# A change to a kernel

A Trainium2 kernel in raw Bass. Each change is traced through the code before it is run; then its result is given, and at the end why.

## The kernel

This version passes the check below. Parts that the changes do not touch are left out, as marked.

~~~python
import concourse.bass as bass
from concourse import mybir
# ... lines 3 to 8 stand in the diff
ACT = mybir.ActivationFunctionType
AX = mybir.AxisListType
N = 1875
E = 60000
D = 256
P = 128
NT = -(-N // P)
NP = NT * P
NLAST = N - (NT - 1) * P
H = 4
HD = D // H
R8 = 8
R2 = 2
GR = 4
EP = GR * P * P
TILES = -(-E // P)
WIN = 16
WINS = -(-N // WIN)
NW = WINS * WIN
STEPS = E // P + WINS
SH = NT
KW = WIN * SH
PAD_DST = 2047
# ... lines 32 to 40 stand in the diff
HEAD = 2
GRPS = (STEPS - HEAD) // FR
assert HEAD + GRPS * FR == STEPS and GRPS % 2 == 1
# ... lines 44 to 46 left out
A_SLO, A_KEY, A_DJ, A_IDX, A_WS, A_WI, A_IOT = (STEPS * i for i in range(7))
A_SEL = 7 * STEPS
A_F = A_SEL + GR * STEPS
A_SUM = A_F + 4 * Q
A_DG = A_SUM + H * STEPS
A_OH = A_DG + Q
A_EV = A_OH + 2 * (P // 2 + KW)
A_BIG = A_EV + 2 * KW
# ... lines 55 to 62 stand in the diff
A_FL = A_BA + H * Q
A_ROW = A_FL + 4 * Q
A_FB = A_BIG
A_WOH = A_FB + FR * D
A_ACC = A_WOH + 4 * 64
A_X = 0
A_XT = A_X + 2 * NP
A_B1 = A_XT + 2 * NP
A_B2 = A_B1 + NT * (D + 2 * H)
A_CH = A_B2 + 2 * NP
# ... lines 73 to 87 stand in the diff
        al_t = nc.dram_tensor("al_table", (NP, H), F32).ap()
        AR = sb("arena", [P, A_END], F32)
        ADJ = sb("adjacency", [P, R2, NW * SH], U16)
        ident = sb("ident", [P, P], F32)
        ones = sb("ones", [P, P], F32)
        ones16 = sb("ones16", [P, P], F16)
        iota128 = sb("iota128", [P, P], F16)
        iota480 = sb("iota480", [P, R2 * KW], F16)
        iota16 = sb("iota16", [P, WIN], F32)
# ... lines 97 to 106 stand in the diff
        RS = sb("ln_rstd", [P, NT], F32)
        RC = sb("recip_count", [P, NT], F32)
        E3 = sb("edge_ends", [P, 2, NT], I32)
        S3 = sb("scores3", [P, 3, NT * H], F32)
        SC16 = sb("edge_cols", [P, 2, H * GR], F32)
        NXT = sb("next_tile", [P, GR, 4], I32)
        FLG = sb("unsorted_flag", [P, 1], I32)
        FLF = sb("unsorted_count", [P, 3], F32)
        RD = sb("lane_ends", [P, 2, GR * H], F32)
        PS = [ctx.enter_context(nc.psum_tensor(f"bank{i}", [P, 512], F32)) for i in range(8)]
        def ar(off, *dims, dt=None):
            n = 1
            for d in dims:
                n *= d
            v = AR[:, off:off + n]
            if len(dims) == 2:
                v = v.rearrange("p (a b) -> p a b", b=dims[1])
            elif len(dims) == 3:
                v = v.rearrange("p (a b c) -> p a b c", b=dims[1], c=dims[2])
            return v
        EARLY = ADJ[:, :, :].rearrange("p r k -> p (r k)").bitcast(F32)
        RL = EARLY[:, 0:4 * Q].bitcast(I32)
        RLv = RL.rearrange("p (n f) -> p n f", f=4)
        LI = EARLY[:, 4 * Q:5 * Q].bitcast(I32)
        LJ = EARLY[:, 5 * Q:6 * Q].bitcast(I32)
        IDd = EARLY[:, 6 * Q:7 * Q]
        IDm = EARLY[:, 7 * Q:8 * Q]
        AT = EARLY[:, 8 * Q:8 * Q + 4 * Q * 2].rearrange("p (a n) -> p a n", a=2)
        TMP = EARLY[:, 16 * Q:20 * Q]
        VL = EARLY[:, 20 * Q:20 * Q + 128].rearrange("p (k n) -> p k n", k=2)
        ELS = EARLY[:, 21 * Q:21 * Q + NT * 64].rearrange("p (t n) -> p t n", n=64)
# ... lines 138 to 151 left out
        SLO, KEY, DJ, IDX, WS, IOT = (ar(o, STEPS) for o in (A_SLO, A_KEY, A_DJ, A_IDX, A_WS, A_IOT))
        WI = ar(A_WI, STEPS).bitcast(I32)
        SEL = ar(A_SEL, GR, STEPS)
        Fl = ar(A_F, 4, Q)
# ... lines 156 to 169 stand in the diff
        FB = ar(A_FB, FR, D)
        WOH = ar(A_WOH, 4, 64)
        ACC = ar(A_ACC, WINS, 64)
        ACCf = ar(A_ACC, WINS * 64)
        ALSf = ar(A_SUM, STEPS * H)
        X, XT = ar(A_X, NT, D), ar(A_XT, 2, NP)
# ... lines 176 to 192 left out
        GT = ar(A_B1, 6, CN)
        CC, HN, X1, X2 = ar(A_B1 + 6 * CN, 2, CN), ar(A_B1 + 8 * CN, 2, CN), ar(A_B1 + 10 * CN, CN), ar(A_B1 + 11 * CN, CN)
        names = """ld_rec ld_w0 ld_xt ld_at ld_e3 consts fields idx_mm idx_ev vl_done tab_mm tab_ev tab_st
# ... lines 196 to 210 stand in the diff
            sp.dma_start(RL.rearrange("p (g n) -> p g n", g=GR),
                         rec[0:EP, :].rearrange("(g t e) f -> t g (e f)", g=GR, t=P)).then_inc(s["ld_rec"], 16)
            sp.dma_start(NXT[:, :, :], rec[P:P + EP, :].rearrange("(g t e) f -> t g e f", g=GR, t=P)[:, :, 0, :])\
              .then_inc(s["ld_rec"], 16)
            sp.dma_start(W0, w0.rearrange("(k p) n -> p k n", k=2)).then_inc(s["ld_w0"], 16)
            sp.dma_start(AT[:, 0, :], a0l.broadcast_to([P, R8 * D])).then_inc(s["ld_at"], 16)
            sp.dma_start(AT[:, 1, :], a0r.broadcast_to([P, R8 * D])).then_inc(s["ld_at"], 16)
            sp.dma_start(XT0, xT.rearrange("(k p) n -> p k n", k=2)).then_inc(s["ld_xt"], 16)
            sp.dma_start(E3[:, :, :], edge0).then_inc(s["ld_e3"], 16)
            sp.dma_start(BC[:, 0:20], cols).then_inc(s["ld_bc"], 16)
            sp.wait_ge(s["flag_ready"], 1)
            unsorted = sp.value_load(FLG[0:1, 0:1], min_val=0, max_val=EP)
# ... lines 223 to 235 stand in the diff
            sp.dma_start(X[0:NLAST, NT - 1, :], x[(NT - 1) * P:N, :]).then_inc(s["ld_x"], 16)
            for r in range(R2):
                sp.dma_start(WREL[:, :, r, :], wrel[r, :, :].rearrange("(k p) n -> p k n", k=2)).then_inc(s["ld_wt1"], 16)
            sp.dma_start(WIH, wih.rearrange("(k p) n -> p k n", k=2)).then_inc(s["ld_wt1"], 16)
            sp.dma_start(W1s, w1.rearrange("(k p) n -> p k n", k=2)).then_inc(s["ld_wt1"], 16)
            sp.dma_start(W2s, w2).then_inc(s["ld_wt1"], 16)
            sp.dma_start(W3s, w3).then_inc(s["ld_wt1"], 16)
            for i, b in enumerate((brow[0:1, :], brow[1:2, :], b3)):
                sp.dma_start(BROW[0:1, i, :], b).then_inc(s["ld_wt1"], 16)
# ... lines 245 to 261 left out
        def _(pool):
# ... lines 263 to 278 left out
            with pool.If(unsorted >= 1):
                g.memset(TRI, 1.0).then_inc(s["srt_t"], 1)
                g.memset(TRIT, 1.0).then_inc(s["srt_t"], 1)
                pool.wait_ge(s["srt_t"], 2)
                g.affine_select(out=TRI, in_=TRI, compare_op=ALU.is_gt, fill=0.0, base=0,
                                pattern=[[-1, P]], channel_multiplier=1)
                g.affine_select(out=TRIT, in_=TRIT, compare_op=ALU.is_gt, fill=0.0, base=0,
                                pattern=[[1, P]], channel_multiplier=-1).then_inc(s["srt_tv"], 1)
                with pool.Fori(0, NTL) as i:
                    pool.wait_ge(s["srt_e"], i + 1)
                    pool.sem_inc(s["pool_gate"], 1)
                    g.indirect_dma_start(out=sorted_t, out_offset=bass.IndirectOffsetOnAxis(ap=POS, axis=0),
                                         in_=RS4, in_offset=None).then_inc(s["srt_put"], 16)
# ... lines 292 to 325 stand in the diff
            last = NGB - 1
# ... lines 327 to 364 stand in the diff
                if c:
                    pool.wait_ge(s["cnt_acc"], c)
                if c == 0:
# ... lines 368 to 372 left out
            for t in range(NT):
                g.indirect_dma_start(out=AG3[:, t, :], out_offset=None, in_=al_t,
                                     in_offset=bass.IndirectOffsetOnAxis(ap=E3[:, 0, t:t + 1], axis=0)).then_inc(s["g3"], 16)
                g.indirect_dma_start(out=G3[:, t, :], out_offset=None, in_=xt_t,
                                     in_offset=bass.IndirectOffsetOnAxis(ap=E3[:, 1, t:t + 1], axis=0)).then_inc(s["g3"], 16)
        @block.scalar
        def _(act):
            a = nc.scalar
            for i in range(NT * 4):
                act.wait_ge(s["feat_mm"], i + 1)
# ... lines 383 to 388 stand in the diff
                act.wait_ge(s["a_mm"], k + 1)
                a_evac(k)
            with act.Fori(0, STEPS // 2 - 1) as i:
                for k in range(2):
# ... lines 393 to 414 stand in the diff
            def xt_evac(n):
                for q in range(4):
                    act.wait_ge(s["xt_mm"], 8 * n + 2 * q + 1)
                    w = min(512, NP - 512 * q)
                    a.activation(XT[:, 0, 512 * q:512 * q + w], PS[2 * q][:, 0:w], ACT.Copy).then_inc(s["xt_eva"], 1)
            ln_sqrt(1)
            xt_evac(0)
            act.wait_ge(s["ld_bc"], 16)
# ... lines 423 to 475 left out
        def _(dve):
            v = nc.vector
            chain = [0]
            def link(ins):
                chain[0] += 1
                ins.then_inc(s["dve_link"], 1)
                dve.wait_ge(s["dve_link"], chain[0])
# ... lines 483 to 490 left out
                v.tensor_copy(DT[:, 0:1], FLF[:, 0:1]).then_inc(s["srt_a"], 1)
# ... lines 492 to 503 left out
                    v.tensor_scalar(HI16, iota16[:, :], DHI[:, bass.ds(i, 1)], None, ALU.is_equal).then_inc(s["srt_oh"], 1)
                    dve.wait_ge(s["srt_hist"], i + 1)
                    v.tensor_tensor(CUR, CUR, PS[3][:, 0:16], ALU.add).then_inc(s["srt_add"], 1)
                    dve.wait_ge(s["srt_add"], i + 1)
                v.tensor_copy(TOT, CUR).then_inc(s["srt_pmm"], 1)
# ... lines 509 to 522 left out
                    v.tensor_scalar(DGc, ident[:, :], DT[:, col], None, ALU.mult).then_inc(s["srt_oh"], 1)
                    dve.wait_ge(s["srt_b"], i + 1)
                    v.tensor_copy(OLT, PS[2][:, 0:P]).then_inc(s["srt_c"], 1)
                    v.tensor_scalar(JNK, PS[1][:, 0:P], DT[:, col], None, ALU.is_equal).then_inc(s["srt_link"], 1)
                    dve.wait_ge(s["srt_link"], i * K + (base + 1))
                    v.tensor_tensor(JNK, JNK, TRI, ALU.mult).then_inc(s["srt_link"], 1)
# ... lines 529 to 531 left out
                    v.tensor_tensor(JNK4[:, 0:16], PS[0][:, 0:16], HI16, ALU.mult).then_inc(s["srt_link"], 1)
                    dve.wait_ge(s["srt_link"], i * K + (base + 3))
                    v.tensor_reduce(RNK[:, 1:2], JNK4[:, 0:16], AX.X, ALU.add).then_inc(s["srt_add"], 1)
                    dve.wait_ge(s["srt_add"], i * 2 + (NTL + 1))
                    v.tensor_copy(RS4, RT[:, bass.ds(i * 4, 4)])
                    v.tensor_tensor(POS, RNK[:, 0:1], RNK[:, 1:2], ALU.add).then_inc(s["srt_e"], 1)
                    v.tensor_tensor(CUR, CUR, PS[3][:, 0:16], ALU.add).then_inc(s["srt_add"], 1)
# ... lines 539 to 546 left out
            v.tensor_reduce(FLF[:, 0:1], LIf.rearrange("p g e -> p (g e)"), AX.X, ALU.add).then_inc(s["flag_cmp"], 1)
            dve.wait_ge(s["flag_mm"], 1)
            v.tensor_copy(FLG[:, 0:1], PS[0][:, 0:1]).then_inc(s["flag_ready"], 1)
            dve.wait_ge(s["flag_ready"], 1)
            unsorted = dve.value_load(FLG[0:1, 0:1], min_val=0, max_val=EP)
            with dve.If(unsorted >= 1):
                sort_records()
            v.tensor_single_scalar(LI, RLv[:, :, 0], P - 1, ALU.bitwise_and)
            link(v.tensor_single_scalar(LJ, RLv[:, :, 0], 7, ALU.arith_shift_right))
# ... lines 556 to 568 stand in the diff
                for k in range(2):
                    link(v.tensor_tensor(TMP, W0[:, k, :], AT[:, lr, :], ALU.mult))
                    ins = v.tensor_reduce(VL[:, k, 32 * lr:32 * lr + 32], TMP.rearrange("p (r d) -> p r d", d=HD),
                                          AX.X, ALU.add)
                    ins.then_inc(s["vl_done"], 1)
                    dve.wait_ge(s["vl_done"], 2 * lr + k + 1)
            dve.wait_ge(s["consts"], 1)
            for g in range(GR):
# ... lines 577 to 584 stand in the diff
            CMP = TMP[:, 0:STEPS // 2 + 1].bitcast(F16)[:, 0:STEPS]
            v.tensor_scalar(CMP, IOT, cnt[:, 1:2], None, ALU.is_ge).then_inc(s["cmp_done"], 1)
            dve.wait_ge(s["ws_mm"], 1)
# ... lines 588 to 593 left out
            last.then_inc(s["sel_ready"], 1)
            dve.wait_ge(s["fld_mm"], 1)
            v.tensor_copy(SLO[:, 0:512], PS[4][:, :])
            v.tensor_copy(SLO[:, 512:STEPS], PS[5][:, 0:STEPS - 512]).then_inc(s["fld_ev"], 1)
            dve.wait_ge(s["fld_mm"], 2)
            v.scalar_tensor_tensor(DJ[:, 0:512], WS[:, 0:512], -float(WIN), PS[6][:, :], ALU.mult, ALU.add)
            v.scalar_tensor_tensor(DJ[:, 512:STEPS], WS[:, 512:STEPS], -float(WIN), PS[7][:, 0:STEPS - 512], ALU.mult, ALU.add)\
             .then_inc(s["fld_ev"], 1)
            dve.wait_ge(s["fld_ev"], 2)
            link(v.tensor_scalar(TMP[:, 0:STEPS], DJ, 0.0, 1e6, ALU.is_lt, ALU.mult))
            link(v.tensor_scalar(TMP[:, 1024:1024 + STEPS], DJ, float(WIN - 1), 1e6, ALU.is_gt, ALU.mult))
            link(v.tensor_tensor(KEY, TMP[:, 0:STEPS], TMP[:, 1024:1024 + STEPS], ALU.add))
            link(v.scalar_tensor_tensor(KEY, DJ, float(SH), KEY, ALU.mult, ALU.add))
# ... lines 607 to 616 stand in the diff
                v.tensor_scalar(OHK[k], iota480[:, :], KEY[:, col], None, ALU.is_equal).then_inc(s["a_oh"], 1)
            def add_step(k, step):
                w = dve.value_load(WI[0:1, bass.ds(step, 1)], min_val=0, max_val=WINS - 1)
                dst = ADJ[:, :, bass.ds(w * KW, KW)]
                v.tensor_tensor(dst, dst, EV[k], ALU.add).then_inc(s["a_add"], 1)
            dve.wait_ge(s["steps_done"], 1)
# ... lines 623 to 631 left out
            for k in range(2):
                dve.wait_ge(s["a_ev"], STEPS - 1 + k)
                dve.wait_ge(s["a_add"], STEPS - 1 + k)
                w = dve.value_load(WI[0:1, STEPS - 2 + k:STEPS - 1 + k], min_val=0, max_val=WINS - 1)
# ... lines 636 to 645 stand in the diff
                link(v.memset(f, 0.0))
            v.tensor_tensor(same[:, :, 1:P], DST[:, :, 1:P], DST[:, :, 0:P - 1], ALU.is_equal)
            link(v.tensor_tensor(sameb[:, :, 0:P - 1], DST[:, :, 0:P - 1], DST[:, :, 1:P], ALU.is_equal))
# ... lines 649 to 662 left out
            def seg_scan(dst, op, mx, back, n):
# ... lines 664 to 685 left out
                src = CR[:, 1:Q] if back else CR[:, 0:Q - 1]
                to = cont[:, 0:Q - 1] if back else cont[:, 1:Q]
                if mx:
                    link(v.tensor_scalar(D1R_[:, 1:Q], lk1, -1.0, BIG, ALU.add, ALU.mult))
                    v.tensor_tensor(to, src, D1R_[:, 1:Q], ALU.add).then_inc(s["cin_ready"], 1)
                else:
                    v.tensor_tensor(to, src, lk1, ALU.mult).then_inc(s["cin_ready"], 1)
                edge = S.rearrange("p h (g e) -> p h g e", g=GR)[:, :, :, e0]
                keep = SC16[:, 0, :].rearrange("p (h g) -> p h g", h=H)
                link(v.tensor_copy(keep, edge))
                dve.wait_ge(s["cin_mm"], n)
                carry = PS[5][:, 0:GR * H].rearrange("p (g h) -> p h g", h=H)
# ... lines 698 to 704 stand in the diff
            link(v.tensor_tensor(flat(FA), flat(FA), flat(BA), ALU.max))
            v.tensor_tensor(flat(S), flat(S), flat(FA), ALU.subtract).then_inc(s["exp_ready"], 1)
            dve.wait_ge(s["exp_done"], 1)
# ... lines 708 to 712 left out
            v.tensor_tensor(flat(S), flat(S), flat(FA), ALU.mult).then_inc(s["alpha_ready"], 1)
# ... lines 714 to 727 left out
                v.tensor_tensor(dst, dst, PS[bank][:, 0:64], ALU.add).then_inc(s["l_acc"], 1)
# ... lines 729 to 762 left out
                v.tensor_tensor(X[:, t, :], X[:, t, :], PS[t % 4][:, 0:D], ALU.add).then_inc(s["ht_add"], 1)
# ... lines 764 to 772 left out
                v.tensor_scalar(MV[:, :, 1], MV[:, :, 1], EPS, None, ALU.add).then_inc(s["var_ready"], 1)
# ... lines 774 to 885 left out
        def _(pe):
            mm = nc.tensor.matmul
            tr = nc.tensor.transpose
# ... lines 889 to 893 left out
            with pe.If(unsorted >= 1):
# ... lines 895 to 901 left out
                pe.wait_ge(s["srt_pmm"], 1)
                pe.wait_ge(s["srt_tv"], 1)
                mm(PS[1][:, 0:16], ones[:, :], CUR, start=True, stop=True)
                mm(PS[2][:, 0:16], TRIT, CUR, start=True, stop=True).then_inc(s["srt_pre"], 1)
                with pe.Fori(0, NTL) as i:
                    pe.wait_ge(s["srt_oh"], i + (NTL + 1))
                    mm(PS[1][:, 0:P], ones[:, :], DGc, start=True, stop=True)
                    tr(PS[2][:, 0:P], OL, ident[:, :])
                    mm(PS[3][:, 0:16], OL, HI16, start=True, stop=True).then_inc(s["srt_b"], 1)
# ... lines 911 to 946 stand in the diff
                for k in range(2):
# ... lines 948 to 953 stand in the diff
                mm(PS[6 + k][:, 0:R2 * KW], OHS[k], OHK[k], start=True, stop=True).then_inc(s["a_mm"], 1)
            with pe.Fori(0, STEPS // 2 - 1) as i:
                for k in range(2):
# ... lines 957 to 966 stand in the diff
                for g in range(GR):
                    ins = tr(PS[4 + j][0:H, P * g:P * (g + 1)], RD[:, j, H * g:H * (g + 1)], ident[:, :])
# ... lines 969 to 1122 left out
def layout(i):
# ... lines 1124 to 1126 left out
    rec = np.zeros((EP + P, 4), np.int32)
    rec[:, 1] = PAD_DST
    rec[:E, 0] = g["src"]
# ... lines 1130 to 1136 stand in the diff
    pick = lambda a: np.concatenate([a[..., 0:D], a[..., 2 * D:4 * D]], -1)
    row = lambda a: c(a.reshape(1, -1))
    cols = c(np.concatenate([g["L0_gnn_h_bias"], g["L1_gnn_b_rel"].reshape(-1), pick(g["L1_gnn_b_ih"]),
# ... lines 1140 to 1166 left out
~~~

## The check

Each version is built for the chip and then run in the instruction-level simulator with its race detector on. The run must end, and the outputs must be finite and agree with the reference within bounds. A version can fail by a data race, a semaphore race, a deadlock, NaN or inf, wrong values, a read of memory that it has not written, or a refusal by the build. The simulator fills memory that was never written with NaN and refuses most reads of bytes that still belong to an earlier tile. The race detector takes semaphore waits and drains, with what follows from them, as order. Queue order serves between TensorE's matmuls and transposes, except in the row-tile case below; on another engine it does not order a compute instruction's write after an earlier compute instruction's read, whatever the distance. It also counts as data races, when nothing orders them, two engines on one PSUM bank and 32-partition quadrant, reads included; two matmuls from different row tiles of one tiling mode into one bank and quadrant; and two Pool instructions in which different Q7 cores both read or both write the same 16 partitions, the cores being counted from each operand's start partition. A wait on an engine's compute instruction covers its earlier compute instructions. Most reads of SBUF or PSUM bytes last written under another tensor's name are refused, padding included.

## Change 1, to the kernel above

~~~diff
--- before.py
+++ after.py
@@ -3,6 +3,7 @@
 from contextlib import ExitStack
 F32 = mybir.dt.float32
 F16 = mybir.dt.float16
+BF16 = mybir.dt.bfloat16
 I32 = mybir.dt.int32
 U16 = mybir.dt.uint16
 ALU = mybir.AluOpType
@@ -32,9 +33,17 @@
 BIG = 1e30
 EPS = 1e-5
 Q = 4 * P
+FW = D + H
+CK = 16
+NCK = STEPS // CK
+CTAIL = STEPS - NCK * CK
+assert NCK % 2 == 0 and CTAIL > 0
+TABS_AT = 14
+SC = -(-STEPS // P)
 GB = 7
 NGB = TILES // GB
 assert NGB * GB == TILES and NGB % 2 == 1
+BATCH = 16 * GB
 N_IT = (NGB - 3) // 2
 LINKS = 4 + 4 * N_IT + 4
 FR = 8
@@ -55,8 +64,14 @@
 A_W0 = A_BIG
 A_XT0 = A_W0 + 2 * R8 * D
 A_FS = A_XT0 + 2 * NP
-A_IE = A_FS + 4 * 512
-A_ID = A_IE + Q
+A_IE = A_DG
+A_RING = A_BIG
+A_KRB = A_RING + 2 * GB * FW
+A_OHT = A_KRB + 2 * CK * P // 2
+A_ERW = A_OHT + 2 * CK * P // 2
+A_ERS = A_ERW + WINS * 3 * H // 2
+A_ET = A_KRB
+A_SELT = A_ET + 2 * 4 * P
 A_S = A_BIG
 A_FA = A_S + H * Q
 A_BA = A_FA + H * Q
@@ -73,15 +88,16 @@
 A_WT = A_CH + 2 * NW
 A_BI = A_WT + 3200
 A_END = A_BI + 4 * D
-assert A_ACC + WINS * 64 <= A_BI and A_ROW + 5 * Q <= A_END and A_ID + Q <= A_END
+assert A_ACC + WINS * 64 <= A_BI and A_ROW + 5 * Q <= A_END and A_ERS + STEPS * H <= A_END
 def build(nc, rec, x, xT, edge0, w0, a0l, a0r, cols, wrel, brow, wih, w1, w2, w3, b3, wp1, bp1, wl1, bl1, wr1, wp2, bp2, wl2, bl2, wr2,
           wt3, a3l, a3r, out):
     ctx = ExitStack()
     with ctx:
         sb = lambda n, s, d: ctx.enter_context(nc.sbuf_tensor(n, s, d))
         sem = lambda n: ctx.enter_context(nc.semaphore(n))
-        feat_t = nc.dram_tensor("feat_table", (NP * R8, D), F32).ap()
-        el_t = nc.dram_tensor("el_table", (NP * R8, H), F32).ap()
+        feat_t = nc.dram_tensor("feat_table", (NP * R8, FW), F32).ap()
+        rows_t = nc.dram_tensor("edge_rows", (TILES * P, D), F32).ap()
+        key_t = nc.dram_tensor("step_keys", (SC * P, P), F16).ap()
         er_t = nc.dram_tensor("er_table", (NP * R8, H), F32).ap()
         xt_t = nc.dram_tensor("xt_table", (NP, D + 2 * H), F32).ap()
         sorted_t = nc.dram_tensor("sorted_records", (EP, 4), I32).ap()
@@ -97,10 +113,8 @@
         pcol = sb("pcol", [P, GR], F32)
         w16col = sb("w16col", [P, 1], F32)
         cnt = sb("cnt", [P, 2], F32)
-        GI = sb("gather_idx", [P, 2, 2 * GB], I32)
-        GO = sb("gather_out", [P, 2, 2 * GB * H], F32)
-        FI = sb("feat_idx", [P, 2, FR], I32)
-        FI0 = sb("feat_idx0", [P, HEAD], I32)
+        GI = sb("gather_idx", [P, 2, GB], I32)
+        TCOL = sb("step_tile", [P, SC], F32)
         BC = sb("bias_cols", [P, 32], F32)
         ST = sb("ln_stats", [P, NT, 6], F32)
         MV = sb("ln_mean_var", [P, NT, 2], F32)
@@ -156,14 +170,26 @@
         DST = Fl[:, 2, :].rearrange("p (g e) -> p g e", g=GR)
         SUM = ar(A_SUM, Q, H)
         ALS = ar(A_SUM, STEPS, H)
-        DG = ar(A_DG, Q)
+        DG = EARLY[:, 22 * Q:23 * Q]
+        LKEY = EARLY[:, 44 * Q:44 * Q + GR * (P + 1)].rearrange("p (g e) -> p g e", g=GR)
+        KEY16 = EARLY[:, 47 * Q:47 * Q + SC * P // 2].bitcast(F16).rearrange("p (c e) -> p c e", e=P)
+        ERF = EARLY[:, 48 * Q:48 * Q + WINS * H].rearrange("p (w h) -> p w h", h=H)
+        ERG = EARLY[:, 49 * Q:49 * Q + WINS * H].rearrange("p (w h) -> p w h", h=H)
+        TI = ar(A_IDX, STEPS).bitcast(I32)
         OHS = [AR[:, A_OH + k * (P // 2 + KW):A_OH + k * (P // 2 + KW) + P // 2].bitcast(F16) for k in range(2)]
         OHK = [AR[:, A_OH + k * (P // 2 + KW) + P // 2:A_OH + (k + 1) * (P // 2 + KW)].bitcast(F16) for k in range(2)]
         EV = [AR[:, A_EV + k * KW:A_EV + (k + 1) * KW].bitcast(U16).rearrange("p (r k) -> p r k", r=R2) for k in range(2)]
         W0 = ar(A_W0, 2, R8 * D)
         XT0 = ar(A_XT0, 2, NP)
         FS = ar(A_FS, 4, 512)
-        IE, ID = ar(A_IE, Q), ar(A_ID, Q)
+        IE = ar(A_IE, Q)
+        RING = ar(A_RING, 2 * GB, FW)
+        KRB = [AR[:, A_KRB + k * CK * P // 2:A_KRB + (k + 1) * CK * P // 2].bitcast(F16) for k in range(2)]
+        OHT = [AR[:, A_OHT + k * CK * P // 2:A_OHT + (k + 1) * CK * P // 2].bitcast(F16) for k in range(2)]
+        ERW = AR[:, A_ERW:A_ERS].bitcast(BF16)
+        ERWv = ERW.rearrange("p (w q h) -> p w q h", q=3, h=H)
+        ERS, ERSf = ar(A_ERS, STEPS, H), ar(A_ERS, STEPS * H)
+        ET, SELT = ar(A_ET, 2, 4 * P), ar(A_SELT, 2, 4 * P)
         S, FA, BA = ar(A_S, H, Q), ar(A_FA, H, Q), ar(A_BA, H, Q)
         FL = ar(A_FL, 4, Q)
         ROW = ar(A_ROW, 5, Q)
@@ -196,15 +222,17 @@
             feat_mm feat_ev diag_done bc_mm cmp_done ws_mm sel_ready fld_mm fld_ev steps_done
             a_oh a_mm a_ev a_add pool_link sum_done lane_in lane_mm lane_ev flags_in flags_mm
             tail_ready tail_mm cin_ready cin_mm exp_ready exp_done alpha_ready als_mm als_ev
-            l_idx l_woh l_mm l_acc ld_x ld_bc ld_wt1 ht_ready ht_mm ht_add var_ready std_ready ln_done xt_mm
+            r_all l_woh l_mm l_acc ld_x ld_bc ld_wt1 ht_ready ht_mm ht_add var_ready std_ready ln_done xt_mm
             xt_eva xt_evd h_mm h_ev m_mm m_ev chunk_ready chunk_used agg_eva agg_evd gate_mm gate_ev
             c_ready tc_ready hn_ready x1_mm x1_ev x2_mm x2_ev x3_mm x3_add ld_wt2 ld_wt3 p_mm p_ev
             cnt_acc cnt_mm cnt_ev o_mm o_ev o_ready sq_done nrm_done h_ready pool_gate vl3_done t_mm t_ev t_st
-            flag_cmp flag_mm flag_ready srt_oh srt_hist srt_add srt_pre srt_pmm srt_a srt_b srt_c srt_d srt_e srt_put srt_link srt_in srt_t srt_tv ld_sorted g3 s3_ready s3_exp out_st dve_link""".split()
+            key_mm key_ev key_st er_st er_ld erw_ready kr_used oht er_mm er_red et_mm et_ev selt sc_mm tiles_ready flag_cmp flag_mm flag_ready srt_oh srt_hist srt_add srt_pre srt_pmm srt_a srt_b srt_c srt_d srt_e srt_put srt_link srt_in srt_t srt_tv ld_sorted g3 s3_ready s3_exp out_st dve_link""".split()
         s = {n: sem(n) for n in names}
         fs_st = [sem(f"feat_stored{i}") for i in range(4)]
         g_done = [sem(f"scores_gathered{i}") for i in range(2)]
-        f_done = [sem(f"feat_gathered{i}") for i in range(FR)]
+        f_done = [sem(f"rows_loaded{i}") for i in range(FR)]
+        r_st = [sem(f"rows_stored{i}") for i in range(2)]
+        k_ld = [sem(f"keys_loaded{i}") for i in range(2)]
         block = ctx.enter_context(nc.Block())
         @block.sync
         def _(sp):
@@ -223,13 +251,43 @@
             with sp.If(unsorted >= 1):
                 sp.dma_start(RT.rearrange("p (t f) -> p t f", f=4),
                              rec[0:EP, :].rearrange("(t e) f -> e t f", e=P)).then_inc(s["srt_in"], 16)
-            sp.wait_ge(s["tab_ev"], 2)
-            sp.dma_start(el_t.rearrange("(t p r) h -> p t (r h)", p=P, r=R8), ELS[:, :, 0:32]).then_inc(s["tab_st"], 16)
-            sp.dma_start(er_t.rearrange("(t p r) h -> p t (r h)", p=P, r=R8), ELS[:, :, 32:64]).then_inc(s["tab_st"], 16)
-            ft = feat_t.rearrange("(t p c r) d -> t p c (r d)", p=P, c=4, r=2)
+            ftr = feat_t.rearrange("(t p r) d -> t p r d", p=P, r=R8)
+            def store_scores():
+                sp.wait_ge(s["tab_ev"], 2)
+                sp.dma_start(er_t.rearrange("(t p r) h -> p t (r h)", p=P, r=R8), ELS[:, :, 32:64]).then_inc(s["er_st"], 16)
+                for t in range(NT):
+                    sp.dma_start(ftr[t, :, :, D:FW], ELS[:, t, 0:32].rearrange("p (r h) -> p r h", h=H)).then_inc(s["tab_st"], 16)
             for i in range(NT * 4):
+                if i == TABS_AT - 2:
+                    store_scores()
                 sp.wait_ge(s["feat_ev"], i + 1)
-                sp.dma_start(ft[i // 4, :, i % 4, :], FS[:, i % 4, :]).then_inc(fs_st[i % 4], 16)
+                c = i % 4
+                sp.dma_start(ftr[i // 4, :, 2 * c:2 * c + 2, 0:D], FS[:, c, :].rearrange("p (r d) -> p r d", d=D))\
+                  .then_inc(fs_st[c], 16)
+            rows_b = rows_t.rearrange("(t p) d -> p t d", p=P)
+            def store(k, tiles):
+                sp.dma_start(rows_b[:, tiles, :], RING[:, GB * k:GB * (k + 1), 0:D]).then_inc(r_st[k], 16)
+            with sp.Fori(0, (NGB - 1) // 2) as i:
+                for k in range(2):
+                    sp.wait_ge(g_done[k], i * BATCH + BATCH)
+                    store(k, bass.ds(i * (2 * GB) + GB * k, GB))
+            sp.wait_ge(g_done[0], ((NGB - 1) // 2 + 1) * BATCH)
+            store(0, slice(GB * (NGB - 1), TILES))
+            for k in range(2):
+                sp.wait_ge(r_st[k], 16 * ((NGB + 1 - k) // 2))
+            sp.wait_ge(s["l_acc"], 1)
+            def load(slot, step):
+                t = sp.value_load(TI[0:1, bass.ds(step, 1)], min_val=0, max_val=TILES - 1)
+                sp.dma_start(FB[:, slot, :], rows_t[bass.ds(t * P, P), :]).then_inc(f_done[slot], 16)
+            for st in range(HEAD + FR):
+                if st >= FR:
+                    sp.wait_ge(s["l_mm"], st - FR + 1)
+                load(st % FR, st)
+            with sp.Fori(0, (GRPS - 1) // 2) as i:
+                for u in range(2 * FR):
+                    st = HEAD + FR + u
+                    sp.wait_ge(s["l_mm"], i * (2 * FR) + (st - FR + 1))
+                    load(st % FR, i * (2 * FR) + st)
             sp.wait_ge(s["l_acc"], STEPS + 1)
             sp.wait_ge(s["ht_ready"], 1)
             sp.dma_start(X[:, 0:NT - 1, :], x[0:(NT - 1) * P, :].rearrange("(t p) d -> p t d", p=P)).then_inc(s["ld_x"], 16)
@@ -292,34 +350,36 @@
                 pool.wait_ge(s["srt_put"], 16 * NTL)
                 pool.dma_start(RL.rearrange("p (g n) -> p g n", g=GR),
                                sorted_t.rearrange("(g t e) f -> t g (e f)", g=GR, t=P)).then_inc(s["ld_sorted"], 16)
+            pool.wait_ge(s["er_st"], 16)
+            pool.dma_start(ERF, er_t[0:NW * R8, :].rearrange("(w c) h -> c w h", c=P)).then_inc(s["er_ld"], 16)
+            pool.wait_ge(s["key_ev"], SC)
+            pool.dma_start(key_t.rearrange("(c p) e -> p c e", p=P), KEY16).then_inc(s["key_st"], 16)
             def issue(k, cols):
-                g.tensor_copy(GI[:, k, 0:GB], IE[:, cols])
-                g.tensor_copy(GI[:, k, GB:2 * GB], ID[:, cols]).then_inc(s["pool_link"], 1)
+                g.tensor_copy(GI[:, k, :], IE[:, cols]).then_inc(s["pool_link"], 1)
             def gathers(k):
-                for j in range(2 * GB):
-                    g.indirect_dma_start(out=GO[:, k, H * j:H * (j + 1)], out_offset=None,
-                                         in_=(el_t if j < GB else er_t),
+                for j in range(GB):
+                    g.indirect_dma_start(out=RING[:, GB * k + j, :], out_offset=None, in_=feat_t,
                                          in_offset=bass.IndirectOffsetOnAxis(ap=GI[:, k, j:j + 1], axis=0))\
                      .then_inc(g_done[k], 16)
             def collect(k, cols):
-                g.tensor_tensor(SUM[:, cols, :].rearrange("p t h -> p (t h)"), GO[:, k, 0:GB * H],
-                                GO[:, k, GB * H:2 * GB * H], ALU.add).then_inc(s["pool_link"], 1)
-            BATCH = 2 * GB * 16
+                g.tensor_copy(SUM[:, cols, :], RING[:, GB * k:GB * (k + 1), D:FW]).then_inc(s["pool_link"], 1)
             g.memset(SUM[:, TILES:Q, :], 0.0).then_inc(s["pool_link"], 1)
-            pool.wait_ge(s["idx_ev"], 2)
-            pool.wait_ge(s["tab_st"], 32)
+            pool.wait_ge(s["idx_ev"], 1)
+            pool.wait_ge(s["tab_st"], 16 * NT)
+            for i in range(4):
+                pool.wait_ge(fs_st[i], NT * 16)
             for b in range(2):
                 issue(b, slice(GB * b, GB * (b + 1)))
                 pool.wait_ge(s["pool_link"], 3 + b)
                 gathers(b)
             with pool.Fori(0, N_IT) as i:
                 for k in range(2):
-                    if k == 0:
-                        pool.wait_ge(g_done[0], i * BATCH + BATCH)
-                    else:
-                        pool.wait_ge(g_done[1], i * BATCH + BATCH)
+                    pool.wait_ge(g_done[k], i * BATCH + BATCH)
+                    pool.sem_inc(s["pool_gate"], 1)
                     collect(k, bass.ds(i * (2 * GB) + GB * k, GB))
                     issue(k, bass.ds(i * (2 * GB) + GB * (k + 2), GB))
+                    pool.wait_ge(r_st[k], i * 16 + 16)
+                    pool.sem_inc(s["pool_gate"], 1)
                     pool.wait_ge(s["pool_link"], i * 4 + (6 + 2 * k))
                     pool.sem_inc(s["pool_gate"], 1)
                     gathers(k)
@@ -327,38 +387,13 @@
             pool.wait_ge(g_done[0], (N_IT + 1) * BATCH)
             collect(0, slice(GB * (last - 2), GB * (last - 1)))
             issue(0, slice(GB * last, GB * NGB))
+            pool.wait_ge(r_st[0], 16 * (N_IT + 1))
             pool.wait_ge(s["pool_link"], LINKS - 2)
             gathers(0)
             pool.wait_ge(g_done[1], (N_IT + 1) * BATCH)
             collect(1, slice(GB * (last - 1), GB * last))
             pool.wait_ge(g_done[0], (N_IT + 2) * BATCH)
             collect(0, slice(GB * last, GB * NGB))
-            def feat(step_slot, idx_ap):
-                g.indirect_dma_start(out=FB[:, step_slot, :], out_offset=None, in_=feat_t,
-                                     in_offset=bass.IndirectOffsetOnAxis(ap=idx_ap, axis=0))\
-                 .then_inc(f_done[step_slot], 16)
-            for i in range(4):
-                pool.wait_ge(fs_st[i], NT * 16)
-            pool.wait_ge(s["l_acc"], 1)
-            pool.wait_ge(s["l_idx"], 1)
-            for st in range(HEAD):
-                feat(st, FI0[:, st:st + 1])
-            pool.wait_ge(s["l_idx"], 2)
-            for u in range(FR):
-                st = HEAD + u
-                if st == FR:
-                    pool.wait_ge(s["l_mm"], FR // 2)
-                feat(st % FR, FI[:, 0, u:u + 1])
-            with pool.Fori(0, (GRPS - 1) // 2) as i:
-                for m in range(2):
-                    pool.wait_ge(s["l_idx"], i * 2 + (3 + m))
-                    pool.sem_inc(s["pool_gate"], 1)
-                    for u in range(FR):
-                        st = HEAD + FR * (1 + m) + u
-                        if st % (FR // 2) == 0:
-                            pool.wait_ge(s["l_mm"], i * (2 * FR) + (st - FR // 2))
-                            pool.sem_inc(s["pool_gate"], 1)
-                        feat(st % FR, FI[:, (m + 1) % 2, u:u + 1])
             CNTS = B2T[:, 0, 0:NW]
             for c in range(SH):
                 pool.wait_ge(s["chunk_ready"], R2 * SH + c + 1)
@@ -383,6 +418,27 @@
                 if i >= 4:
                     act.wait_ge(fs_st[i % 4], 16 * (i // 4))
                 a.activation(FS[:, i % 4, :], PS[i % 4][:, :], ACT.Copy).then_inc(s["feat_ev"], 1)
+            for i in range(4):
+                act.wait_ge(fs_st[i], NT * 16)
+            act.wait_ge(s["feat_mm"], NT * 4)
+            act.wait_ge(s["key_st"], 16)
+            key_row = key_t.rearrange("(a s) e -> a (s e)", a=1)
+            def load_keys(k, at, n):
+                act.dma_start(KRB[k][:, 0:n * P], key_row[:, bass.ds(at * P, n * P)].broadcast_to([P, n * P])).then_inc(k_ld[k], 16)
+            for k in range(2):
+                load_keys(k, CK * k, CK)
+            with act.Fori(0, (NCK - 2) // 2) as i:
+                for k in range(2):
+                    act.wait_ge(s["oht"], i * 2 + (1 + k))
+                    load_keys(k, i * (2 * CK) + CK * (2 + k), CK)
+            act.wait_ge(s["oht"], NCK - 1)
+            load_keys(0, CK * NCK, CTAIL)
+            for c in range(SC):
+                act.wait_ge(s["et_mm"], c + 1)
+                if c >= 2:
+                    act.wait_ge(s["sc_mm"], c - 1)
+                n = min(P, STEPS - P * c)
+                a.activation(ET[0:n, c % 2, :], PS[4 + c % 2][0:n, :], ACT.Copy).then_inc(s["et_ev"], 1)
             def a_evac(k):
                 a.activation(EV[k].rearrange("p r k -> p (r k)"), PS[6 + k][:, 0:R2 * KW], ACT.Copy).then_inc(s["a_ev"], 1)
             for k in range(2):
@@ -393,22 +449,17 @@
                     act.wait_ge(s["a_mm"], i * 2 + (3 + k))
                     act.wait_ge(s["a_add"], i * 2 + (2 + k))
                     a_evac(k)
-            for h in range(H):
-                act.wait_ge(s["lane_mm"], h + 1)
-                a.activation(S[:, h, :], PS[h][:, :], ACT.Copy).then_inc(s["lane_ev"], 1)
+            act.wait_ge(s["r_all"], 1)
+            for g in range(GR):
+                act.wait_ge(s["lane_mm"], g + 1)
+                a.activation(S[:, :, P * g:P * (g + 1)], PS[g][:, :].rearrange("p (h e) -> p h e", h=H), ACT.Copy)\
+                 .then_inc(s["lane_ev"], 1)
             act.wait_ge(s["exp_ready"], 1)
             a.activation(S.rearrange("p h n -> p (h n)"), S.rearrange("p h n -> p (h n)"), ACT.Exp).then_inc(s["exp_done"], 1)
             for h in range(H):
                 act.wait_ge(s["als_mm"], h + 1)
                 a.activation(ALS[:, 0:512, h], PS[2 * h][:, 0:512], ACT.Copy)
                 a.activation(ALS[:, 512:STEPS, h], PS[2 * h + 1][:, 0:STEPS - 512], ACT.Copy).then_inc(s["als_ev"], 1)
-            a.activation(FI0[:, :], IDX[:, 0:HEAD], ACT.Copy).then_inc(s["l_idx"], 1)
-            a.activation(FI[:, 0, :], IDX[:, HEAD:HEAD + FR], ACT.Copy).then_inc(s["l_idx"], 1)
-            with act.Fori(0, (GRPS - 1) // 2) as i:
-                for m in range(2):
-                    act.wait_ge(s["l_mm"], i * (2 * FR) + (HEAD + FR * m))
-                    a.activation(FI[:, (m + 1) % 2, :], IDX[:, bass.ds(i * (2 * FR) + (HEAD + FR * (m + 1)), FR)],
-                                 ACT.Copy).then_inc(s["l_idx"], 1)
             def ln_sqrt(n):
                 act.wait_ge(s["var_ready"], n)
                 a.activation(RS[:, :], MV[:, :, 1], ACT.Sqrt).then_inc(s["std_ready"], 1)
@@ -556,13 +607,17 @@
             v.tensor_copy(Fl[:, 0, :], LI)
             v.scalar_tensor_tensor(Fl[:, 1, :], RLv[:, :, 2], float(KW), LJ, ALU.mult, ALU.add)
             v.tensor_copy(Fl[:, 2, :], RLv[:, :, 1])
-            v.scalar_tensor_tensor(Fl[:, 3, :], RLv[:, :, 0], float(R8), RLv[:, :, 3], ALU.mult, ALU.add)
-            link(v.tensor_scalar(IDm, RLv[:, :, 1], float(N - 1), float(R8), ALU.min, ALU.mult))
-            v.tensor_tensor(IDd, IDm, RLv[:, :, 3], ALU.add).then_inc(s["fields"], 1)
+            link(v.scalar_tensor_tensor(IDm, RLv[:, :, 1], float(R8), RLv[:, :, 3], ALU.mult, ALU.add))
+            dve.wait_ge(s["consts"], 1)
+            for g in range(GR):
+                v.tensor_scalar(LKEY[:, g, P:P + 1], pcol[:, g:g + 1], float(P), None, ALU.mult)
+            link(v.memset(cnt[:, 0:1], 0.0))
+            for g in range(GR):
+                v.tensor_scalar(LKEY[:, g, 0:P], IDm[:, P * g:P * (g + 1)], LKEY[:, g, P:P + 1], None, ALU.add)
+            v.scalar_tensor_tensor(Fl[:, 3, :], RLv[:, :, 0], float(R8), RLv[:, :, 3], ALU.mult, ALU.add)\
+             .then_inc(s["fields"], 1)
             dve.wait_ge(s["idx_mm"], 1)
             v.tensor_copy(IE, PS[4][:, :]).then_inc(s["idx_ev"], 1)
-            dve.wait_ge(s["idx_mm"], 2)
-            v.tensor_copy(ID, PS[5][:, :]).then_inc(s["idx_ev"], 1)
             dve.wait_ge(s["ld_w0"], 16)
             dve.wait_ge(s["ld_at"], 32)
             for lr in range(2):
@@ -577,8 +632,8 @@
                 last = v.tensor_scalar(DG[:, P * g:P * (g + 1)], ident[:, :], DST[:, g, P - 1:P], None, ALU.mult)
             last.then_inc(s["diag_done"], 1)
             dve.wait_ge(s["tab_mm"], 1)
-            v.tensor_copy(ELS[:, 0:8, :].rearrange("p t n -> p (t n)"), PS[0][:, :]).then_inc(s["tab_ev"], 1)
-            v.tensor_copy(ELS[:, 8:NT, :].rearrange("p t n -> p (t n)"), PS[1][:, 0:(NT - 8) * 64]).then_inc(s["tab_ev"], 1)
+            v.tensor_copy(ELS[:, 0:8, :].rearrange("p t n -> p (t n)"), PS[6][:, :]).then_inc(s["tab_ev"], 1)
+            v.tensor_copy(ELS[:, 8:NT, :].rearrange("p t n -> p (t n)"), PS[7][:, 0:(NT - 8) * 64]).then_inc(s["tab_ev"], 1)
             dve.wait_ge(s["bc_mm"], 1)
             link(v.tensor_scalar(TMP[:, 0:Q], PS[4][:, :], w16col[:, 0:1], 0.0, ALU.is_lt, ALU.add, accum_out=cnt[:, 0:1]))
             link(v.tensor_tensor(cnt[:, 1:2], cnt[:, 0:1], pcol[:, 0:1], ALU.add))
@@ -607,10 +662,57 @@
             dve.wait_ge(s["fld_mm"], 3)
             v.tensor_tensor(KEY[:, 0:512], KEY[:, 0:512], PS[4][:, :], ALU.add)
             v.tensor_tensor(KEY[:, 512:STEPS], KEY[:, 512:STEPS], PS[5][:, 0:STEPS - 512], ALU.add)
-            dve.wait_ge(s["fld_mm"], 4)
-            v.tensor_copy(IDX[:, 0:512], PS[6][:, :])
-            v.tensor_copy(IDX[:, 512:STEPS], PS[7][:, 0:STEPS - 512]).then_inc(s["steps_done"], 1)
-            dve.wait_ge(s["tab_st"], 32)
+            v.tensor_tensor(TI, IOT, WS, ALU.subtract).then_inc(s["steps_done"], 1)
+            for c in range(SC):
+                n = min(P, STEPS - P * c)
+                dve.wait_ge(s["key_mm"], c + 1)
+                link(v.tensor_scalar(cnt[:, 0:1], pcol[:, 0:1], float(P * c), float(P), ALU.add, ALU.mult))
+                v.tensor_scalar(TCOL[0:n, c:c + 1], PS[6 + c % 2][0:n, P:P + 1], 1.0 / P, None, ALU.mult)
+                if n < P:
+                    v.memset(KEY16[:, c, :], -1.0)
+                    link(v.memset(TMP[:, 0:1], 0.0))
+                v.tensor_scalar(KEY16[0:n, c, :], PS[6 + c % 2][0:n, 0:P], cnt[0:n, 0:1], None, ALU.subtract)\
+                 .then_inc(s["key_ev"], 1)
+            dve.wait_ge(s["er_ld"], 16)
+            for i in range(4):
+                dve.wait_ge(fs_st[i], NT * 16)
+            dve.wait_ge(s["feat_mm"], NT * 4)
+            link(v.tensor_copy(ERWv[:, :, 0, :], ERF))
+            link(v.tensor_tensor(ERG, ERF, ERWv[:, :, 0, :], ALU.subtract))
+            link(v.tensor_copy(ERWv[:, :, 1, :], ERG))
+            link(v.tensor_tensor(ERF, ERG, ERWv[:, :, 1, :], ALU.subtract))
+            v.tensor_copy(ERWv[:, :, 2, :], ERF).then_inc(s["erw_ready"], 1)
+            def compare(k, n):
+                v.tensor_scalar(OHT[k][:, 0:n * P], KRB[k][:, 0:n * P], pcol[:, 0:1], None, ALU.is_equal).then_inc(s["oht"], 1)
+            def sum_parts(k, at, n):
+                v.tensor_reduce(ERSf[:, bass.ds(at * H, n * H)],
+                                PS[4 + k][:, 0:n * 3 * H].rearrange("p (s q h) -> p s h q", q=3, h=H), AX.X, ALU.add)\
+                 .then_inc(s["er_red"], 1)
+            for k in range(2):
+                dve.wait_ge(k_ld[k], 16)
+                compare(k, CK)
+            with dve.Fori(0, (NCK - 2) // 2) as i:
+                for k in range(2):
+                    dve.wait_ge(s["er_mm"], i * 2 + (1 + k))
+                    sum_parts(k, i * (2 * CK) + CK * k, CK)
+                    dve.wait_ge(k_ld[k], i * 16 + 32)
+                    compare(k, CK)
+            dve.wait_ge(s["er_mm"], NCK - 1)
+            sum_parts(0, CK * (NCK - 2), CK)
+            dve.wait_ge(k_ld[0], 16 * (NCK // 2 + 1))
+            compare(0, CTAIL)
+            dve.wait_ge(s["er_mm"], NCK)
+            sum_parts(1, CK * (NCK - 1), CK)
+            dve.wait_ge(s["er_mm"], NCK + 1)
+            sum_parts(0, CK * NCK, CTAIL)
+            for c in range(SC):
+                n = min(P, STEPS - P * c)
+                if c >= 2:
+                    dve.wait_ge(s["sc_mm"], c - 1)
+                v.tensor_scalar(SELT[0:n, c % 2, :], IOT[0:n, 0:Q], TCOL[0:n, c:c + 1], None, ALU.is_equal).then_inc(s["selt"], 1)
+            dve.wait_ge(s["tab_st"], 16 * NT)
+            dve.wait_ge(s["er_st"], 16)
+            dve.wait_ge(s["key_st"], 16)
             v.memset(ADJ[:, :, :].rearrange("p r k -> p (r k)").bitcast(F32), 0.0).then_inc(s["a_add"], 1)
             def onehots(k, col):
                 v.tensor_scalar(OHS[k], iota128[:, :], SLO[:, col], None, ALU.is_equal)
@@ -636,10 +738,9 @@
                 dst = ADJ[:, :, bass.ds(w * KW, KW)]
                 v.tensor_tensor(dst, dst, EV[k], ALU.add).then_inc(s["a_add"], 1)
             dve.wait_ge(s["pool_link"], LINKS)
-            for i in range(4):
-                dve.wait_ge(fs_st[i], NT * 16)
-            SUMf = SUM.rearrange("p t h -> p (t h)")
-            v.scalar_tensor_tensor(SUMf, SUMf, 0.2, SUMf, ALU.mult, ALU.max).then_inc(s["lane_in"], 1)
+            for k in range(2):
+                dve.wait_ge(r_st[k], 16 * ((NGB + 1 - k) // 2))
+            v.memset(cnt[:, 0:1], 0.0).then_inc(s["r_all"], 1)
             same = FL[:, 0, :].rearrange("p (g e) -> p g e", g=GR)
             sameb = FL[:, 1, :].rearrange("p (g e) -> p g e", g=GR)
             for f in (FL[:, 0, :], FL[:, 1, :]):
@@ -698,7 +799,9 @@
                 link(v.tensor_tensor(edge, keep, carry, op))
                 link(scans())
                 link(v.tensor_copy(edge, keep))
-            dve.wait_ge(s["lane_ev"], H)
+            dve.wait_ge(s["lane_ev"], GR)
+            Sf = S.rearrange("p h n -> p (h n)")
+            link(v.scalar_tensor_tensor(Sf, Sf, 0.2, Sf, ALU.mult, ALU.max))
             seg_scan(FA, ALU.max, True, 0, 1)
             seg_scan(BA, ALU.max, True, 1, 2)
             flat = lambda ap: ap.rearrange("p h n -> p (h n)")
@@ -911,36 +1014,54 @@
                     pe.wait_ge(s["srt_c"], i + 1)
                     mm(PS[0][:, 0:16], OLT, CUR, start=True, stop=True).then_inc(s["srt_d"], 1)
             pe.wait_ge(s["fields"], 1)
-            for j, src in enumerate((Fl[:, 3, :], IDd)):
-                for g in range(GR):
-                    ins = tr(PS[4 + j][:, P * g:P * (g + 1)], src[:, P * g:P * (g + 1)], ident[:, :])
-                ins.then_inc(s["idx_mm"], 1)
-            pe.wait_ge(s["vl_done"], 4)
-            pe.wait_ge(s["ld_xt"], 16)
-            for t in range(NT):
-                for k in range(2):
-                    ins = mm(PS[t // 8][:, 64 * (t % 8):64 * (t % 8 + 1)], XT0[:, k, P * t:P * (t + 1)], VL[:, k, :],
-                             start=(k == 0), stop=(k == 1))
-            ins.then_inc(s["tab_mm"], 1)
-            pe.wait_ge(s["diag_done"], 1)
-            pe.wait_ge(s["idx_ev"], 2)
-            mm(PS[4][:, :], ones[:, :], DG, start=True, stop=True).then_inc(s["bc_mm"], 1)
-            pe.wait_ge(s["cmp_done"], 1)
-            CMP = TMP[:, 0:STEPS // 2 + 1].bitcast(F16)[:, 0:STEPS]
-            mm(PS[5][:, :], ones16[:, :], CMP[:, 0:512], start=True, stop=True)
-            mm(PS[6][:, 0:STEPS - 512], ones16[:, :], CMP[:, 512:STEPS], start=True, stop=True).then_inc(s["ws_mm"], 1)
+            for g in range(GR):
+                ins = tr(PS[4][:, P * g:P * (g + 1)], Fl[:, 3, P * g:P * (g + 1)], ident[:, :])
+            ins.then_inc(s["idx_mm"], 1)
+            def score_tables():
+                pe.wait_ge(s["vl_done"], 4)
+                for t in range(NT):
+                    for k in range(2):
+                        ins = mm(PS[6 + t // 8][:, 64 * (t % 8):64 * (t % 8 + 1)], XT0[:, k, P * t:P * (t + 1)],
+                                 VL[:, k, :], start=(k == 0), stop=(k == 1))
+                ins.then_inc(s["tab_mm"], 1)
+            def last_destinations():
+                pe.wait_ge(s["diag_done"], 1)
+                pe.wait_ge(s["idx_ev"], 1)
+                mm(PS[4][:, :], ones[:, :], DG, start=True, stop=True).then_inc(s["bc_mm"], 1)
+            def windows_begun():
+                pe.wait_ge(s["tab_ev"], 2)
+                pe.wait_ge(s["cmp_done"], 1)
+                CMP = TMP[:, 0:STEPS // 2 + 1].bitcast(F16)[:, 0:STEPS]
+                mm(PS[5][:, :], ones16[:, :], CMP[:, 0:512], start=True, stop=True)
+                mm(PS[6][:, 0:STEPS - 512], ones16[:, :], CMP[:, 512:STEPS], start=True, stop=True).then_inc(s["ws_mm"], 1)
             def select(lhs, b0):
                 for (bank, lo, hi) in ((b0, 0, 512), (b0 + 1, 512, STEPS)):
                     for g in range(GR):
                         ins = mm(PS[bank][:, 0:hi - lo], lhs(g), SEL[:, g, lo:hi], start=(g == 0), stop=(g == GR - 1))
                 return ins
-            pe.wait_ge(s["sel_ready"], 1)
-            for n, f in enumerate((0, 2, 1, 3)):
+            def step_field(n, f):
+                if n == 0:
+                    pe.wait_ge(s["sel_ready"], 1)
                 if n >= 2:
                     pe.wait_ge(s["fld_ev"], n - 1)
                 select(lambda g: Fl[:, f, P * g:P * (g + 1)], 4 + 2 * (n % 2)).then_inc(s["fld_mm"], 1)
-            pe.wait_ge(s["tab_ev"], 2)
+            def step_keys(c):
+                pe.wait_ge(s["fld_ev"], 2)
+                if c >= 2:
+                    pe.wait_ge(s["key_ev"], c - 1)
+                n = min(P, STEPS - P * c)
+                for g in range(GR):
+                    ins = mm(PS[6 + c % 2][0:n, 0:P + 1], SEL[:, g, P * c:P * c + n], LKEY[:, g, :],
+                             start=(g == 0), stop=(g == GR - 1))
+                ins.then_inc(s["key_mm"], 1)
+            between = {TABS_AT: score_tables, 16: last_destinations, 19: windows_begun, 22: lambda: step_field(0, 0),
+                       24: lambda: step_field(1, 2), 27: lambda: step_field(2, 1)}
+            between.update({30 + 2 * c: (lambda c=c: step_keys(c)) for c in range(SC)})
+            pe.wait_ge(s["ld_xt"], 16)
+            pe.wait_ge(s["ld_w0"], 16)
             for i in range(4 * NT):
+                if i in between:
+                    between[i]()
                 t, c = i // 4, i % 4
                 if i >= 4:
                     pe.wait_ge(s["feat_ev"], i - 3)
@@ -948,6 +1069,47 @@
                     ins = mm(PS[c][:, :], XT0[:, k, P * t:P * (t + 1)], W0[:, k, 512 * c:512 * (c + 1)],
                              start=(k == 0), stop=(k == 1))
                 ins.then_inc(s["feat_mm"], 1)
+            def er_step(k, j, step):
+                w = pe.value_load(WI[0:1, bass.ds(step, 1)], min_val=0, max_val=WINS - 1)
+                return mm(PS[4 + k][:, 3 * H * j:3 * H * (j + 1)], OHT[k][:, P * j:P * (j + 1)],
+                          ERW[:, bass.ds(w * (3 * H), 3 * H)], start=True, stop=True)
+            pe.wait_ge(s["steps_done"], 1)
+            pe.wait_ge(s["erw_ready"], 1)
+            for k in range(2):
+                pe.wait_ge(s["oht"], k + 1)
+                for j in range(CK):
+                    ins = er_step(k, j, CK * k + j)
+                ins.then_inc(s["er_mm"], 1)
+            with pe.Fori(0, (NCK - 2) // 2) as i:
+                for k in range(2):
+                    pe.wait_ge(s["oht"], i * 2 + (3 + k))
+                    pe.wait_ge(s["er_red"], i * 2 + (1 + k))
+                    for j in range(CK):
+                        ins = er_step(k, j, i * (2 * CK) + (CK * (2 + k) + j))
+                    ins.then_inc(s["er_mm"], 1)
+            pe.wait_ge(s["oht"], NCK + 1)
+            pe.wait_ge(s["er_red"], NCK - 1)
+            for j in range(CTAIL):
+                ins = er_step(0, j, CK * NCK + j)
+            ins.then_inc(s["er_mm"], 1)
+            pe.wait_ge(s["er_red"], NCK + 1)
+            def step_transposes(c):
+                n = min(P, STEPS - P * c)
+                if c >= 2:
+                    pe.wait_ge(s["et_ev"], c - 1)
+                for h in range(H):
+                    ins = tr(PS[4 + c % 2][0:n, P * h:P * (h + 1)], ERS[:, P * c:P * c + n, h], ident[:, :])
+                ins.then_inc(s["et_mm"], 1)
+            step_transposes(0)
+            for c in range(SC):
+                if c + 1 < SC:
+                    step_transposes(c + 1)
+                n = min(P, STEPS - P * c)
+                pe.wait_ge(s["et_ev"], c + 1)
+                pe.wait_ge(s["selt"], c + 1)
+                for g in range(GR):
+                    ins = mm(PS[g][:, :], SELT[0:n, c % 2, P * g:P * (g + 1)], ET[0:n, c % 2, :], start=(c == 0), stop=False)
+                ins.then_inc(s["sc_mm"], 1)
             pe.wait_ge(s["steps_done"], 1)
             for k in range(2):
                 pe.wait_ge(s["a_oh"], k + 1)
@@ -957,10 +1119,10 @@
                     pe.wait_ge(s["a_oh"], i * 2 + (3 + k))
                     pe.wait_ge(s["a_ev"], i * 2 + (1 + k))
                     mm(PS[6 + k][:, 0:R2 * KW], OHS[k], OHK[k], start=True, stop=True).then_inc(s["a_mm"], 1)
-            pe.wait_ge(s["lane_in"], 1)
-            for h in range(H):
-                for g in range(GR):
-                    ins = tr(PS[h][:, P * g:P * (g + 1)], SUM[:, P * g:P * (g + 1), h], ident[:, :])
+            pe.wait_ge(s["pool_link"], LINKS)
+            for g in range(GR):
+                for h in range(H):
+                    ins = mm(PS[g][:, P * h:P * (h + 1)], SUM[:, P * g:P * (g + 1), h], ident[:, :], start=False, stop=True)
                 ins.then_inc(s["lane_mm"], 1)
             pe.wait_ge(s["flags_in"], 1)
             for j in range(2):
@@ -1130,7 +1292,6 @@
     rec[:E, 1] = g["dst"]
     rec[:E, 2] = g["edge_type_2"]
     rec[:E, 3] = g["edge_type_8"]
-    rec[:E] = rec[np.random.default_rng(1).permutation(E)]
     xT = np.zeros((D, NP), np.float32)
     xT[:, :N] = g["x"].T
     w_ih = g["L1_gnn_W_ih"].T
~~~

### Trace

1. The hunks in order.
 - Constants: BF16, FW=260, CK=16, NCK=36, CTAIL=10, SC=5, BATCH=112. Arena offsets A_IE (now A_DG), A_RING, A_KRB, A_OHT, A_ERW, A_ERS, A_ET, A_SELT.
 - DRAM: feat_t rows widened to 260, el_t gone, rows_t and key_t new. GI smaller; GO, FI and FI0 gone; TCOL new.
 - Views: DG moves into EARLY at 22Q; LKEY 44Q, KEY16 47Q, ERF 48Q, ERG 49Q; TI on IDX; RING, KRB, OHT, ERW, ERS, ET, SELT.
 - Semaphores: key_*, er_*, oht, et_*, selt, sc_mm, r_st, k_ld, r_all.
 - SP: stores the score tables at i=12, stores feature rows, stores gathered rows, loads FB per step.
 - Pool: ERF load, key store, one gather per tile, collect by copy.
 - ACT: key loads, ET evacuation, lane evacuation per g.
 - DVE: LKEY, tables from PS[6]/PS[7], TI, KEY16, ERW split, compares, SELT, r_all.
 - PE: tables and fields placed between feature matmuls, er steps, transposes, accumulation into PS[0..3].
 - Host: the permutation of rec is dropped.

2. Sizes. STEPS=468+118=586 and Q=512. A_DG=10838, A_OH=11350, A_BIG=12438. W0 is 12438..16534, XT0 16534..20374, FS 20374..22422. RING is 12438..16078, KRB 16078..18126, OHT 18126..20174, ERW 20174..20882, ERS 20882..23226; A_END=23480, so the assert holds. ET 16078..17102 and SELT 17102..18126 fill KRB exactly.

3. Pool counts. The printed wait `3 + b` after the memset and issue b implies one earlier pool_link increment in the left-out lines. The prologue reaches 4. Trip 0, k=0: collect 5, issue 6, wait 6. k=1: wait 8. Trip 31, k=1: 124+8=132. The tail waits for LINKS-2=134 after collect 133 and issue 134, and the total is 136=LINKS. Consistent.

4. Does gathers(k) overwrite RING before its store has read it? Pool waits `r_st[k], i * 16 + 16`. SP stores batch 2i+k only after g_done[k] reaches (i+1)*112, and raises r_st[k] to 16(i+1). The collect, a Pool read of the same slot, is covered by the pool_link wait before the gathers. The tail waits for r_st[0] at 16*33, which store 33 of slot 0 gives. SP stores 34 batches on slot 0 and 33 on slot 1; (67+1)//2=34 and 67//2=33 match. Closed.

5. Does RING overwrite W0 while feature matmuls read it? Pool waits until every fs_st reaches 15*16, so all stores, evacuations and the matmuls before them are finished. ACT's KRB load and DVE's ERW writes have the same waits plus feat_mm=60. Closed.

6. Key pipeline. ACT loads k=0,1, then 17 trips load chunks 2..35, each after oht i*2+1+k, and the tail loads chunk 36 after oht 35. DVE compares chunk 0,1, then waits k_ld at i*16+32; the tail waits k_ld[0] at 16*19=304, which is 1+17+1=19 loads. PE waits oht 37 and er_red 35, both reached: 34 sums in the loop plus sum 35. Closed.

7. ET over KRB: ACT writes after et_mm, and PE reaches the transposes only after er_red 37, by which time all compares have run. SELT is written by DVE after the last sum, which waits er_mm 37, itself after oht 37. Closed.

8. Now the EARLY views, each new range against its neighbours. RL 0..4Q, LI and LJ to 6Q, IDd and IDm to 8Q, AT 8Q..16Q, TMP 16Q..20Q, VL 20Q..20Q+128. ELS is `EARLY[:, 21 * Q:21 * Q + NT * 64]`, that is 10752..11712, since 15*64=960. The new `DG = EARLY[:, 22 * Q:23 * Q]` is 11264..11776. The two share columns 11264..11712. Columns 11264 on are exactly `ELS[:, 8:NT, :]`, because 8*64=512. LKEY 22528..23044, KEY16 24064..24384, ERF 24576..25048 and ERG 25088..25560 are disjoint, all below 28320.

9. Are the lives of DG and ELS disjoint? DVE writes DG for g=0..3 and raises diag_done. Next on DVE: `dve.wait_ge(s["tab_mm"], 1)`, then ELS[:,0:8] from PS[6] and ELS[:,8:15] from PS[7], tab_ev=2. DVE waits for nothing of bc_mm before this; `dve.wait_ge(s["bc_mm"], 1)` stands after both copies.

10. PE side. At i=14 score_tables raises tab_mm. Two feature matmuls follow (i=14,15). At i=16 last_destinations waits diag_done 1 and idx_ev 1, both raised by DVE before the ELS copies, and runs `mm(PS[4][:, :], ones[:, :], DG, ...)`. Does anything order that read before the ELS copy? The copy waits only on tab_mm, which precedes bc_mm. Does anything order it after? The tab_ev wait is in windows_begun, at i=19, behind the read. feat_ev waits follow ACT, whose evacuations depend on PE and fs_st. SP's fs_st can reach PE through feat_ev: store_scores waits tab_ev 2 before SP's i=12 store.

11. Does that chain order the read after the copy? At i=16, PE has passed feat_ev 12 (i=15 waits i-3=12), so ACT evacuated index 11, which needs fs_st[3]≥32, the store of index 7. The SP stores behind tab_ev begin at index 12. No chain through tab_ev reaches PE by i=16. The read and the DVE write therefore have no order in either direction. If the copy came first, the broadcast destinations would be replaced by score values as well.

12. Previously DG lay in the arena at A_DG, apart from ELS; IE now takes that place. IE is written by DVE after idx_mm and read by Pool after idx_ev. PSUM PS[4]: idx transposes, then bc_mm after idx_ev; clean.

13. Forecast. The DG/ELS overlap is met on every schedule, early in the kernel: PE reads DG in SBUF while DVE may write the same 448 columns, with no semaphore between them. Wrong windows would follow, but the unordered pair itself is what the race detector should report first.

Verdict before the run: it fails with a data race (chance of passing: 4 in 100).

### Result

The version failed with a data race.

~~~text
RaceCondition: Single-core race (core 0)
WRITE(adjacency) without proper synchronization with prior op READ(adjacency) which is PE instruction #68, but this WRITE is only synchronized with PE instructions through #63.
Prior Instruction I-4370 :  PE Matmult wait:S[idx_ev]>=1 out=[dt.float32@bank4_set:[[512, 128], [1, 512]]] in=[dt.float32@adjacency_set+11264:[[28320, 128], [1, 512]], dt.float32@ones_set:[[128, 128], [1, 128]]] start_tensor_calc=True stop_tensor_calc=True tile_size=(128, 128) tile_position=(0, 0)  update:S[bc_mm]++1
Current Instruction I-2069 : DVE TensorCopy out=[dt.float32@adjacency_set+11264:[[28320, 128], [1, 448]]] in=[dt.float32@bank7_set:[[512, 128], [1, 448]]]  update:S[tab_ev]++1
~~~

## Why change 1 failed

Another version passed the same check. Against the failing version:

~~~diff
--- before.py
+++ after.py
@@ -123,6 +123,7 @@
         E3 = sb("edge_ends", [P, 2, NT], I32)
         S3 = sb("scores3", [P, 3, NT * H], F32)
         SC16 = sb("edge_cols", [P, 2, H * GR], F32)
+        SCOL = sb("step_times_128", [P, SC], F32)
         NXT = sb("next_tile", [P, GR, 4], I32)
         FLG = sb("unsorted_flag", [P, 1], I32)
         FLF = sb("unsorted_count", [P, 3], F32)
@@ -170,7 +171,7 @@
         DST = Fl[:, 2, :].rearrange("p (g e) -> p g e", g=GR)
         SUM = ar(A_SUM, Q, H)
         ALS = ar(A_SUM, STEPS, H)
-        DG = EARLY[:, 22 * Q:23 * Q]
+        DG = EARLY[:, 43 * Q:44 * Q]
         LKEY = EARLY[:, 44 * Q:44 * Q + GR * (P + 1)].rearrange("p (g e) -> p g e", g=GR)
         KEY16 = EARLY[:, 47 * Q:47 * Q + SC * P // 2].bitcast(F16).rearrange("p (c e) -> p c e", e=P)
         ERF = EARLY[:, 48 * Q:48 * Q + WINS * H].rearrange("p (w h) -> p w h", h=H)
@@ -664,14 +665,15 @@
             v.tensor_tensor(KEY[:, 512:STEPS], KEY[:, 512:STEPS], PS[5][:, 0:STEPS - 512], ALU.add)
             v.tensor_tensor(TI, IOT, WS, ALU.subtract).then_inc(s["steps_done"], 1)
             for c in range(SC):
+                link(v.tensor_scalar(SCOL[:, c:c + 1], pcol[:, 0:1], float(P * c), float(P), ALU.add, ALU.mult))
+            for c in range(SC):
                 n = min(P, STEPS - P * c)
                 dve.wait_ge(s["key_mm"], c + 1)
-                link(v.tensor_scalar(cnt[:, 0:1], pcol[:, 0:1], float(P * c), float(P), ALU.add, ALU.mult))
                 v.tensor_scalar(TCOL[0:n, c:c + 1], PS[6 + c % 2][0:n, P:P + 1], 1.0 / P, None, ALU.mult)
                 if n < P:
                     v.memset(KEY16[:, c, :], -1.0)
                     link(v.memset(TMP[:, 0:1], 0.0))
-                v.tensor_scalar(KEY16[0:n, c, :], PS[6 + c % 2][0:n, 0:P], cnt[0:n, 0:1], None, ALU.subtract)\
+                v.tensor_scalar(KEY16[0:n, c, :], PS[6 + c % 2][0:n, 0:P], SCOL[0:n, c:c + 1], None, ALU.subtract)\
                  .then_inc(s["key_ev"], 1)
             dve.wait_ge(s["er_ld"], 16)
             for i in range(4):
@@ -1122,7 +1124,8 @@
             pe.wait_ge(s["pool_link"], LINKS)
             for g in range(GR):
                 for h in range(H):
-                    ins = mm(PS[g][:, P * h:P * (h + 1)], SUM[:, P * g:P * (g + 1), h], ident[:, :], start=False, stop=True)
+                    ins = mm(PS[g][:, P * h:P * (h + 1)], SUM[:, P * g:P * (g + 1), h], ident[:, :],
+                             start=False, stop=(h == H - 1))
                 ins.then_inc(s["lane_mm"], 1)
             pe.wait_ge(s["flags_in"], 1)
             for j in range(2):
~~~

The message pairs the PE matmul `mm(PS[4][:, :], ones[:, :], DG, ...)` with the DVE copy `v.tensor_copy(ELS[:, 8:NT, :]..., PS[7]...)`. Change 1 set `DG = EARLY[:, 22 * Q:23 * Q]`, columns 11264 to 11776. ELS starts at 21Q = 10752 and runs 15*64 = 960 columns, to 11712. The overlap is 448 columns from 11264, as printed.

The copy waits only for tab_mm. On PE, tab_mm is followed by the feature groups i=14 and i=15, four matmuls, then the DG matmul. This fits the message: ordered through #63, read at #68. DVE waits for bc_mm only after both copies, and PE waits for tab_ev only in `windows_begun`. Neither order is enforced.

The kernel before the change kept DG at A_DG in the arena, apart from ELS. The repair `DG = EARLY[:, 43 * Q:44 * Q]` puts it at 22016 to 22528, past ELS and ending where LKEY begins. The shared bytes are gone, so this cures the fault.

The deciding rule is the task's check, two engines' accesses that nothing orders. The Trainium skill's architecture page likewise calls unsynced concurrent access to the same memory a real hazard. On a chip, if the copy lands first, the broadcast sums score values into the destinations and the window counts go wrong (not run).

The trace in hindsight. The forecast was right. Step 8 found the overlap; steps 9 to 11 showed that no semaphore orders it, and the message confirms both ends.

Step 10 is false in "Two feature matmuls follow (i=14,15)": each index issues k=0 and k=1, so four follow, which with the broadcast gives #63 to #68. Step 13's "Wrong windows would follow" holds only if the copy lands before the read.

Step 3 rests on one left-out pool_link increment. The trace also never tested the reuse of `cnt[:, 0:1]` in the KEY16 loop: the write for c=1 follows c=0's read on DVE, and `key_mm` 2 does not depend on `key_ev` 1. By the stated check this is likely a second race (not run).

To carry over. When a scratch view moves into a shared region, intersect its columns with every live view there, then check that a wait orders the other engine's last read before the overlapping write.
